# A change to a kernel

A Trainium2 kernel in raw Bass. Each change is traced through the code before it is run; then its result is given, and at the end why.

## The inputs

From the reference program:

~~~python
kernel_name = 'mk_prb_d1_jaxref_r4_1e84d6'
_drawn_inputs = setup_inputs
def setup_inputs(seed: int=0):
    np.random.seed(seed)
    _w = jnp.asarray
    def _L0_attn_setup():
        import jax, jax.numpy as jnp
        import numpy as np
        N_HEADS = 16
        HEAD_DIM = 64
        ROPE_THETA = 10000.0
        EPS = 1e-06
        def _rmsnorm(x, w):
            rms = jnp.sqrt(jnp.mean(jnp.square(x), axis=-1, keepdims=True) + EPS)
            return x / rms * w
        def _rope(x, cos, sin):
            x1, x2 = jnp.split(x, 2, axis=-1)
            return jnp.concatenate([x1 * cos - x2 * sin, x1 * sin + x2 * cos], axis=-1)
        key = jax.random.key(seed)
        ks = jax.random.split(key, 3)
        B, T, C = (2, 512, 256)
        x = jax.random.normal(ks[0], (B, T, C), dtype=jnp.float32)
        wqkv = jax.random.normal(ks[1], (3 * N_HEADS * HEAD_DIM, C), dtype=jnp.float32) * C ** (-0.5)
        wo = jax.random.normal(ks[2], (C, N_HEADS * HEAD_DIM), dtype=jnp.float32) * (N_HEADS * HEAD_DIM) ** (-0.5)
        q_norm_w = jnp.ones((HEAD_DIM,), dtype=jnp.float32)
        k_norm_w = jnp.ones((HEAD_DIM,), dtype=jnp.float32)
        return {'x': x, 'wqkv': wqkv, 'wo': wo, 'q_norm_w': q_norm_w, 'k_norm_w': k_norm_w}
    _L0_attn_in = _L0_attn_setup()
    def _L0_ffn_setup():
        import jax, jax.numpy as jnp
        import numpy as np
        B, S, H, E = (2, 2048, 256, 8)
        SCALE = 0.5
        key = jax.random.key(seed)
        k1, k2 = jax.random.split(key)
        x = jax.random.normal(k1, (B, S, H), dtype=jnp.float32)
        gate_w = jax.random.normal(k2, (E, H), dtype=jnp.float32) * 0.02
        coeff = SCALE * (1.0 + 0.05 * jnp.arange(E, dtype=jnp.float32))
        expert_w = coeff[:, None, None] * jnp.eye(H, dtype=jnp.float32)
        return {'x': x, 'gate_w': gate_w, 'expert_w': expert_w}
    _L0_ffn_in = _L0_ffn_setup()
    _d = {'L0_attn_x': _L0_attn_in['x'], 'L0_attn_wqkv': _L0_attn_in['wqkv'], 'L0_attn_wo': _L0_attn_in['wo'], 'L0_attn_q_norm_w': _L0_attn_in['q_norm_w'], 'L0_attn_k_norm_w': _L0_attn_in['k_norm_w'], 'L0_ffn_gate_w': _L0_ffn_in['gate_w'], 'L0_ffn_expert_w': _L0_ffn_in['expert_w']}
    _x0 = _d['L0_attn_x']
    _d['L0_attn_x'] = jax.random.normal(jax.random.fold_in(jax.random.key(seed), 1), (16, 512, 256), dtype=_x0.dtype)
    del _x0
    return _d
def setup_inputs(seed=0):
    import zlib
    import numpy as np
    out = dict(_drawn_inputs(seed))
    spreads = {'L0_attn_q_norm_w': (1.0, 0.6), 'L0_attn_k_norm_w': (1.0, 0.6)}
    factors = {}
    for name, (base, spread) in spreads.items():
        noise = np.random.default_rng([zlib.crc32(name.encode()), seed]).standard_normal(out[name].shape)
        drawn = base * np.exp(spread * noise) if base else spread * noise
        out[name] = jnp.asarray(drawn.astype(out[name].dtype))
    for name, factor in factors.items():
        out[name] = (out[name] * factor).astype(out[name].dtype)
    return out
~~~

## The kernel

This version passes the check below. Parts that the changes do not touch are left out, as marked.

~~~python
# ... lines 1 to 4 stand in the diff
from concourse.alu_op_type import AluOpType as ALU
ACT = mybir.ActivationFunctionType
AX = mybir.AxisListType
F32 = mybir.dt.float32
# ... lines 9 to 14 stand in the diff
HEADS_OF_PAIR = 2
PAIRS = HEADS // HEADS_OF_PAIR
SCALE = D ** -0.5
RMS_EPS = 1e-6
LN_EPS = 1e-5
# ... lines 20 to 30 stand in the diff
    def __call__(self, sem, by=1):
        self.n[sem] = self.n.get(sem, 0) + by
        return self.n[sem]
def block_program(nc, x, wqkv_t, wo_t, norm_w, rope_cos, rope_sin, expert_t, out):
    B, T, C = x.shape
    NT = T // P
    NC = C // P
# ... lines 38 to 44 stand in the diff
        def sb(name, shape, dt=F32):
            return ctx.enter_context(nc.sbuf_tensor(name, shape, dt))
# ... lines 47 to 53 stand in the diff
        nw = sb("nw", [P, 2, D])
# ... lines 55 to 67 stand in the diff
        ln_rstd = sb("ln_rstd", [P, NT])
# ... lines 69 to 75 stand in the diff
        qk_rot = sb("qk_rot", [P, NT, 2 * PW])
# ... lines 77 to 87 left out
        row_inv = sb("row_inv", [P, NT, 2, D])
# ... lines 89 to 94 stand in the diff
        ps_o = ctx.enter_context(nc.psum_tensor("ps_o", [P, 512], F32))
        s_consts_dve = sem("s_consts_dve")
        s_iota_dve = sem("s_iota_dve")
        s_pool_self = sem("s_pool_self")
# ... lines 99 to 104 left out
        s_x_free = sem("s_x_free")
# ... lines 106 to 109 left out
        s_xt_hi = sem("s_xt_hi")
        s_xt_lo = sem("s_xt_lo")
# ... lines 112 to 115 left out
        s_products = sem("s_products")
# ... lines 117 to 125 left out
        s_prob_t = sem("s_prob_t")
# ... lines 127 to 129 left out
        s_o = sem("s_o")
# ... lines 131 to 143 stand in the diff
            return u % PAIRS
        def batch_of(u):
            return u // PAIRS
        def gate_cols(u):
            return E if pair_of(u) == 0 else 0
        def tile(t):
            return slice(t * P, (t + 1) * P)
        def width(k):
# ... lines 152 to 176 stand in the diff
            cols = PAIRS * 3 * PW // 2
# ... lines 178 to 187 stand in the diff
                             (t_sin[:, :, 0, :], rope_sin)):
                sp.dma_start(dst, src).then_inc(s_consts_dve, 16)
            for n, (dst, src) in enumerate(weight_chunks()):
                if n >= 2:
# ... lines 192 to 223 stand in the diff
            def rotate(u, t):
                cos, sin, rot = [y.rearrange("p (h two d) -> p h two d", two=2, d=D // 2)
                                 for y in (qk_cos[:, t % 2, :], qk_sin[:, t % 2, :], qk_rot[:, t, :])]
                pool.wait_ge(s_products, NT * u + t + 1)
# ... lines 228 to 230 left out
            def scale(u, ts):
                pool.wait_ge(s_sums, NT * u + ts[-1] + 1)
                pool.tensor_tensor(rms_inv[:, ts[0]:ts[-1] + 1, :], ss[:, ts[0]:ts[-1] + 1, :], neg_half[:, :, :],
                                   ALU.pow).then_inc(s_pool_self, 1)
                pool.wait_ge(s_pool_self, seen(s_pool_self))
                for t in ts:
# ... lines 237 to 242 stand in the diff
                        pool.wait_ge(s_qk_t, 2 * (u + 1))
                    rotate(u + 1, 0)
                    rotate(u + 1, 1)
                    scale(u + 1, (0, 1))
                    rotate(u + 1, 2)
                    rotate(u + 1, 3)
# ... lines 249 to 254 stand in the diff
        @block.scalar
        def _(act):
# ... lines 257 to 263 stand in the diff
                n = NT * u + t
# ... lines 265 to 268 left out
                if gate:
                    act.activation(scores_g[:, t, :], ps_g[qkv_bank(u, t)][:, 0:E], ACT.Copy).then_inc(s_gate, 1)
                act.activation(v[:, u % 3, t, :], ps[:, 2 * PW:3 * PW], ACT.Copy).then_inc(s_v, 1)
            def take_qk(u):
                for n, dst in enumerate((k_t, q_t)):
                    act.wait_ge(s_qk_t, 2 * u + n + 1)
                    act.activation(dst[:, 0, :], ps_g[qk_bank(u, n)][:, :], ACT.Copy).then_inc(s_qk_hi, 1)
            def softmax(u, k):
                i, w, n = ITEMS[k], width(k), NT * u + k
                act.wait_ge(s_max, n + 1)
                for h in range(HEADS_OF_PAIR):
                    r = act.activation(prob[:, n % 2, h, 0:w], ps_s[:, h, 0:w], ACT.Exp, bias=neg_max[:, i, h:h + 1],
                                       scale=1.0, accum_out=row_sum[:, u % 2, i, h:h + 1])
                    r.then_inc(s_prob, 1)
            def take_pt(u, k):
                i, w = ITEMS[k], width(k)
                act.wait_ge(s_pt, NT * u + k + 1)
                act.activation(prob_t[:, :, 0:i + 1, tile(i)], ps_p[:, :, 0:w].rearrange("p h (j q) -> p h j q", q=P),
                               ACT.Copy).then_inc(s_prob_t, 1)
            def take_inverse(u):
                act.wait_ge(s_inv_ps, u + 1)
                if u >= 1:
                    act.wait_ge(s_o_n, u)
                act.activation(inv_t[:, :], ps_g[g_bank(u + 1, "inv")][:, :], ACT.Copy).then_inc(s_inv_t, 1)
# ... lines 293 to 299 stand in the diff
                    softmax(u, 0)
                if live(u + 1):
# ... lines 302 to 304 left out
                if live(u):
                    softmax(u, 1)
# ... lines 307 to 326 stand in the diff
        @block.tensor
        def _(pe):
            until = [(), (), ()]
            def bank(i, *released):
                for sem, n in until[i]:
                    pe.wait_ge(sem, n)
                until[i] = released
                return ps_g[i]
            def product(ps, lhs, rhs, parts):
                for c in parts:
                    for a, b in TERMS:
                        r = pe.matmul(ps, lhs(a, c), rhs(b, c), start=(c == parts[0] and (a, b) == TERMS[0]),
                                      stop=(c == parts[-1] and (a, b) == TERMS[-1]))
                return r
            def transpose_xn(b):
                pe.wait_ge(s_xn_pe, b + 1)
# ... lines 343 to 349 stand in the diff
                at = E - gate + pair_of(u) * 3 * PW
# ... lines 351 to 369 stand in the diff
                r.then_inc(s_proj, 1)
            def transpose_qk(u):
                pe.wait_ge(s_scaled, u + 1)
                for n in range(2):
                    ps = bank(qk_bank(u, n), (s_qk_lo, 2 * u + n + 1))
                    for t in range(NT):
                        r = pe.transpose(ps[:, tile(t)], qk_rot[:, t, tile(1 - n)], ident[:, :])
                    r.then_inc(s_qk_t, 1)
            def scores(u, k):
# ... lines 379 to 383 left out
                for m, (a, b) in enumerate(TERMS):
                    for h in range(HEADS_OF_PAIR):
                        rows = slice(h * D, (h + 1) * D)
                        pe.matmul(ps_s[:, h, 0:w], q_t[rows, a, tile(i)], k_t[rows, b, 0:w],
                                  start=(m == 0), stop=(m == 2))
                for h in range(HEADS_OF_PAIR):
                    r = pe.matmul(ps_s[:, h, tile(i)], ident_b[:, :], mask_b[:, :], start=False, stop=True,
                                  skip_group_check=True)
                r.then_inc(s_scores, 1)
            def transpose_probs(u, k):
                n = NT * u + k
                pe.wait_ge(s_prob, 2 * (n + 1))
                if n >= 1:
                    pe.wait_ge(s_prob_t, n)
                for h in range(HEADS_OF_PAIR):
# ... lines 399 to 414 stand in the diff
                for i in range(NT):
                    r = pe.transpose(ps[:, tile(i)], row_inv[:, i, :, :].rearrange("p h d -> p (h d)"),
# ... lines 417 to 422 stand in the diff
                    transpose_probs(u - 1, 3)
                if live(u + 1):
                    qkv(u + 1, 0)
                    qkv(u + 1, 1)
                    qkv(u + 1, 2)
# ... lines 428 to 456 stand in the diff
            for u in units:
                unit(u)
        @block.vector
        def _(dve):
            seen = Seen(dve)
            def own(r):
                r.then_inc(s_dve_self, 1)
                dve.wait_ge(s_dve_self, seen(s_dve_self))
            def row_stats(b):
# ... lines 466 to 470 left out
                for t in range(NT):
                    r = dve.bn_aggr(ln_mv[:, t, :], ln_stat[:, t, :])
                own(r)
# ... lines 474 to 492 stand in the diff
                    r = dve.max(top[:, t, :], scores_g[:, t, :])
                own(r)
                for t in range(NT):
# ... lines 496 to 504 stand in the diff
                if n >= 2:
                    dve.wait_ge(s_rot, n - 1)
                src = ps_g[qkv_bank(u, t)][:, gate:gate + 2 * PW].rearrange("p (n h d) -> p n h d", n=2, h=2)
# ... lines 508 to 510 left out
                r.then_inc(s_products, 1)
                dve.tensor_reduce(ss[:, t, :], qk_sq[:, t % 2, :, :], AX.X, ALU.add).then_inc(s_sums, 1)
            def take_qk(u):
                for n, dst in enumerate((k_t, q_t)):
                    dve.wait_ge(s_qk_hi, 2 * u + n + 1)
                    dve.tensor_tensor(dst[:, 1, :], ps_g[qk_bank(u, n)][:, :], dst[:, 0, :].bitcast(F32), ALU.subtract)\
                        .then_inc(s_qk_lo, 1)
            def row_max(u, k):
                i, w = ITEMS[k], width(k)
                dve.wait_ge(s_scores, NT * u + k + 1)
                dve.tensor_reduce(neg_max[:, i, :], ps_s[:, :, 0:w], AX.X, ALU.max, negate=True).then_inc(s_max, 1)
# ... lines 522 to 526 left out
            def normalise_o(u):
                dve.wait_ge(s_inv_t, u + 1)
                dve.wait_ge(s_o, u + 1)
                dve.tensor_tensor(o_n[:, :], ps_o[:, :], inv_t[:, :], ALU.mult).then_inc(s_o_n, 1)
            def take_o(u):
# ... lines 532 to 558 stand in the diff
                if live(u + 1):
# ... lines 560 to 562 left out
                if live(u):
# ... lines 564 to 575 stand in the diff
                    if pair_of(u) == STATS_PAIR:
# ... lines 577 to 592 stand in the diff
            own(dve.tensor_scalar(nw[:, 0, :], nw[:, 0, :], SCALE * D, None, ALU.mult))
            for table in (t_cos, t_sin):
                own(dve.tensor_copy(table[:, :, 1, :], table[:, :, 0, :]))
                for t in range(NT):
                    dve.tensor_tensor(table[:, t, :, :], table[:, t, :, :], nw[:, :, :], ALU.mult)
            for n, (dst, src) in enumerate(weight_chunks()):
                dve.wait_ge(w_loaded[n % 2], 16 * (n // 2 + 1))
                w = staged[:, (n % 2) * chunk:(n % 2) * chunk + src.free_size()]
                own(dve.tensor_copy(dst[:, 0, :], w))
# ... lines 602 to 607 stand in the diff
def rope_tables(T, half):
    f = np.float32
    expo = (np.arange(0, 2 * half, 2, dtype=f) / f(2 * half)).astype(np.float64)
    inv = (1.0 / (10000.0 ** expo).astype(f).astype(np.float64)).astype(f)
    ang = (np.arange(T, dtype=f)[:, None] * inv).astype(np.float64)
    return np.cos(ang).astype(f), np.sin(ang).astype(f)
def kernel(**inputs):
# ... lines 615 to 617 left out
    B, T, C = x.shape
# ... lines 619 to 621 left out
    wo_t = np.asarray(inputs["L0_attn_wo"]).reshape(C, PAIRS, 2 * D).transpose(2, 1, 0)
# ... lines 623 to 625 left out
    expert_t = np.asarray(inputs["L0_ffn_expert_w"]).reshape(-1, C, ncp, P).transpose(3, 2, 0, 1)
# ... lines 627 to 637 left out
    args = [nc.dram_tensor(k, a.shape, mybir.dt.from_np(a.dtype), kind="ExternalInput").ap() for k, a in arrays.items()]
    args.append(nc.dram_tensor("out", x.shape, F32, kind="ExternalOutput").ap())
# ... lines 640 to 642 left out
~~~

## The check

Each version is built for the chip and then run in the instruction-level simulator with its race detector on. The run must end, and the outputs must be finite and agree with the reference within bounds. A version can fail by a data race, a semaphore race, a deadlock, NaN or inf, wrong values, a read of memory that it has not written, or a refusal by the build. The simulator fills memory that was never written with NaN and refuses most reads of bytes that still belong to an earlier tile.

## Change 1, to the kernel above

~~~diff
--- before.py
+++ after.py
@@ -1,4 +1,5 @@
 from contextlib import ExitStack
+from functools import lru_cache
 import numpy as np
 import concourse.bass as bass
 from concourse import mybir
@@ -9,6 +10,7 @@
 F32R = mybir.dt.float32r
 BF16 = mybir.dt.bfloat16
 U32 = mybir.dt.uint32
+I32 = mybir.dt.int32
 P = 128
 HEADS = 16
 D = 64
@@ -20,11 +22,12 @@
 MASKED = -1e30
 TERMS = ((0, 0), (0, 1), (1, 0))
 ITEMS = (1, 3, 2, 0)
-USES = ("qkv0", "qkv1", "qkv2", "qkv3", "inv", "proj", "experts0", "xt0", "xt1", "kt", "qt", "experts1")
+GROUP = 2
 STATS_PAIR = 4
 NORM_PAIR = 5
 XT_PAIR = 6
 START_PAIR = 7
+CHOOSE_PAIR = 0
 class Seen:
     def __init__(self, eng):
         self.eng, self.n = eng, {}
@@ -38,7 +41,10 @@
     E = expert_t.shape[2]
     PW = 2 * D
     U = B * PAIRS
-    assert PW == P and E == PAIRS and C == 2 * P and T == 512
+    G = B // GROUP
+    GT = GROUP * NT
+    NS = GT + E - 1
+    assert PW == P and E == PAIRS and C == 2 * P and T == 512 and B % GROUP == 0 and GROUP == 2
     x_rows = x.rearrange("b (t p) c -> b p t c", p=P)
     out_rows = out.rearrange("b (t p) c -> b p t c", p=P)
     with ExitStack() as ctx:
@@ -47,7 +53,6 @@
         def sem(name):
             return ctx.enter_context(nc.semaphore(name))
         w_qkv = sb("w_qkv", [P, 2, NC, E + PAIRS * 3 * PW], F32R)
-        w_exp = sb("w_exp", [P, 2, NC, E, C], F32R)
         w_out = sb("w_out", [P, 2, PAIRS, C], F32R)
         t_cos = sb("t_cos", [P, NT, 2, D])
         t_sin = sb("t_sin", [P, NT, 2, D])
@@ -55,13 +60,17 @@
         ident = sb("ident", [P, P])
         ident_b = sb("ident_b", [P, P], BF16)
         mask_b = sb("mask_b", [P, P], BF16)
-        expert_no = sb("expert_no", [P, E])
-        expert_no_i = sb("expert_no_i", [P, E], mybir.dt.int32)
+        counts_i = sb("counts_i", [P, NS], I32)
+        tile_no = sb("tile_no", [P, NS])
+        thresholds = sb("thresholds", [P, GT])
+        tri_b = sb("tri_b", [P, P], BF16)
+        ones_b = sb("ones_b", [P, P], BF16)
+        before = sb("before", [P, E, E])
         neg_half = sb("neg_half", [P, 2, 4])
         xin = sb("xin", [P, NT, C])
-        xn = sb("xn", [P, NT, C])
-        acc = sb("acc", [P, 2, NT, C])
-        xn_t = sb("xn_t", [P, 2, 2, NC, T], F32R)
+        xn = sb("xn", [P, GROUP, NT, C])
+        acc = sb("acc", [P, 4, NT, C])
+        xn_t = sb("xn_t", [P, 2, NC, T], F32R)
         ln_stat = sb("ln_stat", [P, NT, 6])
         ln_mv = sb("ln_mv", [P, NT, 2])
         ln_ve = sb("ln_ve", [P, NT])
@@ -69,7 +78,25 @@
         top = sb("top", [P, NT, 8])
         top_i = sb("top_i", [P, NT, 8], U32)
         chosen = sb("chosen", [P, NT])
-        onehot = sb("onehot", [P, NT, E])
+        onehot = sb("onehot", [P, GT, E])
+        onehot_b = sb("onehot_b", [P, (GT + 1) * E], BF16)
+        rank = sb("rank", [P, GT + 1, E])
+        filled = sb("filled", [P, E, GT])
+        tiles_of_e = sb("tiles_of_e", [P, E])
+        earlier = sb("earlier", [P, E, E])
+        first_tile = sb("first_tile", [P, E])
+        end_tile = sb("end_tile", [P, E])
+        passed = sb("passed", [P, NS, E])
+        tile_expert = sb("tile_expert", [P, NS])
+        tile_expert_i = sb("tile_expert_i", [P, 2, NS], I32)
+        slot_of_e = sb("slot_of_e", [P, GT, E])
+        slot = sb("slot", [P, GT])
+        slot_i = sb("slot_i", [P, 2, GT], U32)
+        w_tile = sb("w_tile", [P, 2, 2, NC, C], F32R)
+        x_rows_s = sb("x_rows_s", [P, 2, C])
+        x_cols_s = sb("x_cols_s", [P, 2, 2, NC, P], F32R)
+        y_rows_s = sb("y_rows_s", [P, 2, C])
+        y_back = sb("y_back", [P, NT, C])
         scores_g = sb("scores_g", [P, NT, E])
         qk_cos = sb("qk_cos", [P, 2, 2 * PW])
         qk_sin = sb("qk_sin", [P, 2, 2 * PW])
@@ -89,6 +116,9 @@
         inv_t = sb("inv_t", [P, T])
         o_n = sb("o_n", [P, T])
         o_t = sb("o_t", [P, 2, 4, T], F32R)
+        w_dram = nc.dram_tensor("w_dram", [E, P, 2, NC, C], F32).ap()
+        x_dram = [nc.dram_tensor(f"x_dram{n}", [NS * P, C], F32).ap() for n in range(2)]
+        y_dram = [nc.dram_tensor(f"y_dram{n}", [NS * P, C], F32).ap() for n in range(2)]
         ps_g = [ctx.enter_context(nc.psum_tensor(f"ps_g{i}", [P, 512], F32)) for i in range(3)]
         ps_s = ctx.enter_context(nc.psum_tensor("ps_s", [P, 2, 512], F32))
         ps_p = ctx.enter_context(nc.psum_tensor("ps_p", [P, 2, 512], F32))
@@ -131,13 +161,33 @@
         s_o_n = sem("s_o_n")
         s_o_hi = sem("s_o_hi")
         s_o_lo = sem("s_o_lo")
+        s_onehot = sem("s_onehot")
+        s_rank = sem("s_rank")
+        s_rank_taken = sem("s_rank_taken")
+        s_slots = sem("s_slots")
+        s_x_zero = sem("s_x_zero")
+        s_zeroed = sem("s_zeroed")
+        s_scattered = sem("s_scattered")
+        s_xs_loaded = [sem(f"s_xs_loaded{i}") for i in range(2)]
+        s_w_tile = [sem(f"s_w_tile{i}") for i in range(2)]
+        s_we_loaded = [sem(f"s_we_loaded{i}") for i in range(2)]
+        s_we_split = sem("s_we_split")
+        s_we_stored = [sem(f"s_we_stored{i}") for i in range(2)]
+        s_wo_loaded = sem("s_wo_loaded")
+        s_wo_split = sem("s_wo_split")
+        s_xs_t = sem("s_xs_t")
+        s_xs_hi = sem("s_xs_hi")
+        s_xs_lo = sem("s_xs_lo")
         s_expert = sem("s_expert")
-        s_expert_added = sem("s_expert_added")
+        s_ys = sem("s_ys")
+        s_y_stored = [sem(f"s_y_stored{i}") for i in range(2)]
+        s_y_back = sem("s_y_back")
+        s_y_added = sem("s_y_added")
         s_proj = sem("s_proj")
         s_proj_added = sem("s_proj_added")
-        s_out_stored = sem("s_out_stored")
+        s_out_stored = [sem(f"s_out_stored{i}") for i in range(2)]
         block = ctx.enter_context(nc.Block())
-        units = range(-1, U + 3)
+        units = range(-1, U + 4)
         def live(u):
             return 0 <= u < U
         def pair_of(u):
@@ -152,25 +202,67 @@
             return (ITEMS[k] + 1) * P
         def turns_x(u):
             return pair_of(u) == XT_PAIR and 0 <= batch_of(u) and batch_of(u) + 1 < B
+        def ranks_in(u):
+            return batch_of(u) // GROUP if live(u) and u % (GROUP * PAIRS) == PAIRS else None
+        def slots_in(u):
+            return ranks_in(u - 1)
+        @lru_cache(None)
+        def sorted_tiles(u):
+            found = []
+            for g in range(G):
+                for s in range(NS):
+                    if u == (U - 5 + s // 3 if g == G - 1 else g * GROUP * PAIRS + 11 + s):
+                        found.append(g * NS + s)
+            return tuple(found)
+        def back_in(u):
+            for b in range(B):
+                g, half = divmod(b, GROUP)
+                if u == (U + half if g == G - 1 else g * GROUP * PAIRS + 27 + half):
+                    return b
+            return None
+        def added_in(u):
+            if u == U + 3:
+                return B - 1
+            b = back_in(u - 1)
+            return None if b == B - 1 else b
+        def projection(u):
+            if not 3 <= u < U + 3:
+                return None
+            return divmod(u - 3, 2)
+        @lru_cache(None)
+        def uses(u):
+            found = []
+            if live(u + 1):
+                found += ["qkv0", "qkv1", "qkv2", "qkv3"]
+            tiles = sorted_tiles(u)
+            found += [f"xs{i}" for i in tiles[0:2]]
+            if live(u - 1):
+                found += ["inv"]
+            found += [f"ex{i}" for i in tiles[0:1]] + [f"xs{i}" for i in tiles[2:3]] + [f"ex{i}" for i in tiles[1:3]]
+            if live(u + 1):
+                found += ["kt", "qt"]
+            if turns_x(u):
+                found += ["xt0", "xt1"]
+            if ranks_in(u) is not None:
+                found += ["rank"]
+            if projection(u):
+                found += ["proj"]
+            return tuple(found)
+        @lru_cache(None)
+        def uses_until(u):
+            return NC if u < 0 else uses_until(u - 1) + len(uses(u - 1))
         def g_bank(u, use):
-            at = 0
-            for n in range(-1, u):
-                at += len(USES) if turns_x(n) else len(USES) - 2
-            uses = USES if turns_x(u) else [n for n in USES if n not in ("xt0", "xt1")]
-            return (at + uses.index(use)) % 3
+            return (uses_until(u) + uses(u).index(use)) % 3
         def qkv_bank(u, t):
             return g_bank(u - 1, f"qkv{t}")
         def qk_bank(u, n):
             return g_bank(u - 1, ("kt", "qt")[n])
         def xt_bank(b, c):
             return g_bank((b - 1) * PAIRS + XT_PAIR, f"xt{c}") if b else c
-        def expert_bank(u, t):
-            return g_bank(u, f"experts{t // 2}")
-        def projection(u):
-            if not 3 <= u < U + 3:
-                return None
-            group, half = divmod(u - 3, 2)
-            return group, half, g_bank(u, "proj")
+        def tile_unit(i):
+            return next(u for u in units if i in sorted_tiles(u))
+        def loads(i):
+            return 16 * (i // 2 + 1)
         chunk = 2 * P * NT * 2
         staged = prob_t[:, :, :, :].rearrange("p a t n -> p (a t n)")
         def weight_chunks():
@@ -178,10 +270,8 @@
             for c in range(NC):
                 for at, n in ((0, E + cols), (E + cols, cols)):
                     yield w_qkv[:, :, c, at:at + n], wqkv_t[:, c, at:at + n]
-            for c in range(NC):
-                yield (w_exp[:, :, c, :, :].rearrange("p a e n -> p a (e n)"),
-                       expert_t[:, c, :, :].rearrange("p e n -> p (e n)"))
-            yield (w_out[:, :, :, :].rearrange("p a h n -> p a (h n)"), wo_t.rearrange("p h n -> p (h n)"))
+        wo_raw = acc[:, 2:4, :, :].rearrange("p a t (n c) -> p (a t n) c", c=C)
+        we_raw = y_back[:, :, :].rearrange("p (n k) c -> p n k c", n=2)
         @block.sync
         def _(sp):
             for dst, src in ((xin[:, :, :], x_rows[0]), (nw[:, :, :], norm_w), (t_cos[:, :, 0, :], rope_cos),
@@ -192,32 +282,81 @@
                     sp.wait_ge(s_w_free, n - 1)
                 at = (n % 2) * chunk
                 sp.dma_start(staged[:, at:at + src.free_size()], src).then_inc(w_loaded[n % 2], 16)
-            for b in range(B + 1):
-                if 0 < b:
-                    for half in range(2):
-                        rows = slice(2 * half, 2 * half + 2)
-                        sp.wait_ge(s_proj_added, PAIRS * (b - 1) + PAIRS - 1 + half)
-                        sp.dma_start(out_rows[b - 1][:, rows, :], acc[:, (b - 1) % 2, rows, :]).then_inc(s_out_stored, 16)
-                if b + 1 < B:
+            sp.dma_start(wo_raw, wo_t).then_inc(s_wo_loaded, 16)
+            sp.wait_ge(s_x_zero, 1)
+            for n in range(2):
+                sp.dma_start(x_dram[n].rearrange("(s p) c -> p s c", p=P),
+                             xn[:, 1, 0:1, :].to_broadcast([P, NS, C])).then_inc(s_zeroed, 16)
+            for e in range(2):
+                sp.dma_start(we_raw[:, e, :, :], expert_t[:, :, e, :]).then_inc(s_we_loaded[e], 16)
+            def fetch(i):
+                g, s = divmod(i, NS)
+                if i >= 2:
+                    sp.wait_ge(s_xs_t, i - 1)
+                    sp.wait_ge(s_expert, i - 1)
+                sp.wait_ge(s_scattered, 16 * GT * (g + 1))
+                sp.dma_start(x_rows_s[:, i % 2, :], x_dram[g % 2][s * P:(s + 1) * P, :]).then_inc(s_xs_loaded[i % 2], 16)
+                sp.wait_ge(s_slots, g + 1)
+                for n in range(2):
+                    sp.wait_ge(s_we_stored[n], 16 * E // 2)
+                e = sp.value_load(tile_expert_i[0:1, g % 2, s:s + 1], min_val=0, max_val=E - 1)
+                sp.dma_start(w_tile[:, i % 2, :, :, :].rearrange("p a c n -> p (a c n)").bitcast(F32),
+                             w_dram[bass.ds(e, 1), :, :, :, :].rearrange("e p a c n -> p (e a c n)"))\
+                    .then_inc(s_w_tile[i % 2], 16)
+            def store(i):
+                g, s = divmod(i, NS)
+                sp.wait_ge(s_ys, i + 1)
+                sp.dma_start(y_dram[g % 2][s * P:(s + 1) * P, :], y_rows_s[:, i % 2, :]).then_inc(s_y_stored[i % 2], 16)
+            def unit(u):
+                if 0 <= u < E:
+                    sp.wait_ge(s_we_split, u + 1)
+                    sp.dma_start(w_dram[u], w_tile[:, u % 2, :, :, :].bitcast(F32)).then_inc(s_we_stored[u % 2], 16)
+                    if u + 2 < E:
+                        sp.dma_start(we_raw[:, u % 2, :, :], expert_t[:, :, u + 2, :]).then_inc(s_we_loaded[u % 2], 16)
+                b = batch_of(u) + 1
+                if pair_of(u) == START_PAIR and b + 1 < B:
                     sp.wait_ge(s_x_free, b + 1)
                     sp.dma_start(xin[:, :, :], x_rows[b + 1]).then_inc(s_x_loaded, 16)
-            sp.wait_ge(s_out_stored, 16 * 2 * B)
+                if u == E:
+                    fetch(0)
+                    fetch(1)
+                for i in sorted_tiles(u):
+                    store(i)
+                    if i + 2 < G * NS:
+                        fetch(i + 2)
+                b = added_in(u)
+                if b is not None:
+                    sp.wait_ge(s_y_added, b + 1)
+                    sp.dma_start(out_rows[b], acc[:, b % 4, :, :]).then_inc(s_out_stored[b % 2], 16)
+            for u in units:
+                unit(u)
+            for n in range(2):
+                sp.wait_ge(s_out_stored[n], 16 * B // 2)
         @block.gpsimd
         def _(pool):
             seen = Seen(pool)
             pool.memset(ident[:, :], 0.0)
             pool.memset(ident_b[:, :], 0.0)
             pool.memset(mask_b[:, :], 0.0)
+            pool.memset(tri_b[:, :], 0.0)
+            pool.memset(ones_b[:, :], 1.0)
+            pool.memset(before[:, :, :], 0.0)
+            pool.memset(onehot_b[:, GT * E:], 0.0)
+            pool.memset(xn[:, 1, 0, :], 0.0).then_inc(s_x_zero, 1)
             pool.memset(neg_half[:, :, :], -0.5)
             pool.memset(qk_sq[:, :, :, D:D + 1], D * RMS_EPS)
-            pool.iota(expert_no_i[:, :], [[1, E]], base=0, channel_multiplier=0).then_inc(s_pool_self, 1)
+            pool.iota(counts_i[:, :], [[1, NS]], base=0, channel_multiplier=0).then_inc(s_pool_self, 1)
             pool.wait_ge(s_pool_self, seen(s_pool_self))
             for m in (ident, ident_b):
                 pool.affine_select(out=m[:, :], in_=m[:, :], compare_op=ALU.not_equal, fill=1.0,
                                    base=0, pattern=[[-1, P]], channel_multiplier=1)
             pool.affine_select(out=mask_b[:, :], in_=mask_b[:, :], compare_op=ALU.is_ge, fill=MASKED,
+                               base=0, pattern=[[-1, P]], channel_multiplier=1)
+            pool.affine_select(out=tri_b[:, :], in_=tri_b[:, :], compare_op=ALU.is_ge, fill=1.0,
                                base=0, pattern=[[-1, P]], channel_multiplier=1).then_inc(s_masks_pe, 1)
-            pool.tensor_copy(expert_no[:, :], expert_no_i[:, :]).then_inc(s_iota_dve, 1)
+            pool.affine_select(out=before[:, :, :], in_=before[:, :, :], compare_op=ALU.is_ge, fill=1.0,
+                               base=0, pattern=[[-1, E], [1, E]], channel_multiplier=0)
+            pool.tensor_copy(tile_no[:, :], counts_i[:, :]).then_inc(s_iota_dve, 1)
             def row_deviations(b):
                 pool.wait_ge(s_var_pool, b + 1)
                 pool.tensor_tensor(ln_rstd[:, :], ln_ve[:, :], neg_half[:, 0, :], ALU.pow).then_inc(s_rstd_dve, 1)
@@ -237,6 +376,23 @@
                     rot = qk_rot[:, t, :].rearrange("p (n d) -> p n d", d=D)
                     r = pool.tensor_tensor(rot, rot, rms_inv[:, t, :].unsqueeze(2).to_broadcast([P, 4, D]), ALU.mult)
                 return r
+            def scatter_rows(g):
+                pool.wait_ge(s_slots, g + 1)
+                if g == 0:
+                    pool.wait_ge(s_zeroed, 32)
+                for t in range(GT):
+                    pool.indirect_dma_start(x_dram[g % 2], bass.IndirectOffsetOnAxis(ap=slot_i[:, g % 2, t:t + 1], axis=0),
+                                            xn[:, t // NT, t % NT, :], None).then_inc(s_scattered, 16)
+            def gather_rows(b):
+                g, half = divmod(b, GROUP)
+                for n in range(2):
+                    pool.wait_ge(s_y_stored[n], 16 * ((NS * (g + 1) + 1 - n) // 2))
+                if b >= 1:
+                    pool.wait_ge(s_y_added, b)
+                for t in range(NT):
+                    at = slot_i[:, g % 2, half * NT + t:half * NT + t + 1]
+                    pool.indirect_dma_start(y_back[:, t, :], None, y_dram[g % 2],
+                                            bass.IndirectOffsetOnAxis(ap=at, axis=0)).then_inc(s_y_back, 16)
             def unit(u):
                 if live(u + 1):
                     if u >= 0:
@@ -249,6 +405,10 @@
                     scale(u + 1, (2, 3)).then_inc(s_scaled, 1)
                 if live(u) and pair_of(u) == STATS_PAIR and batch_of(u) + 1 < B:
                     row_deviations(batch_of(u) + 1)
+                if slots_in(u) is not None:
+                    scatter_rows(slots_in(u))
+                if back_in(u) is not None:
+                    gather_rows(back_in(u))
             row_deviations(0)
             for u in units:
                 unit(u)
@@ -257,7 +417,7 @@
             def take_xt(b):
                 for c in range(NC):
                     act.wait_ge(s_xt, NC * b + c + 1)
-                    act.activation(xn_t[:, b % 2, 0, c, :], ps_g[xt_bank(b, c)][:, :], ACT.Copy).then_inc(s_xt_hi, 1)
+                    act.activation(xn_t[:, 0, c, :], ps_g[xt_bank(b, c)][:, :], ACT.Copy).then_inc(s_xt_hi, 1)
             def take_qkv(u, t):
                 gate = gate_cols(u)
                 ps = ps_g[qkv_bank(u, t)][:, gate:]
@@ -293,7 +453,17 @@
             def take_o(u):
                 act.wait_ge(s_o_n, u + 1)
                 act.activation(o_t[:, 0, u % 4, :], o_n[:, :], ACT.Copy).then_inc(s_o_hi, 1)
+            def take_xs(u, i):
+                act.wait_ge(s_xs_t, i + 1)
+                act.activation(x_cols_s[:, i % 2, 0, :, :].rearrange("p c t -> p (c t)"), ps_g[g_bank(u, f"xs{i}")][:, 0:C],
+                               ACT.Copy).then_inc(s_xs_hi, 1)
+            def take_ys(u, i):
+                act.wait_ge(s_expert, i + 1)
+                if i >= 2:
+                    act.wait_ge(s_y_stored[i % 2], loads(i - 2))
+                act.activation(y_rows_s[:, i % 2, :], ps_g[g_bank(u, f"ex{i}")][:, 0:C], ACT.Copy).then_inc(s_ys, 1)
             def unit(u):
+                tiles = sorted_tiles(u)
                 if live(u - 1):
                     take_pt(u - 1, 3)
                 if live(u):
@@ -307,20 +477,32 @@
                     take_pt(u, 0)
                 if live(u + 1):
                     take_qkv(u + 1, 3)
+                for i in tiles[0:2]:
+                    take_xs(u, i)
+                if live(u):
+                    softmax(u, 2)
                 if live(u - 1):
                     take_inverse(u - 1)
                 if live(u):
-                    softmax(u, 2)
                     take_pt(u, 1)
                 if live(u - 1):
                     take_o(u - 1)
+                for i in tiles[0:1]:
+                    take_ys(u, i)
+                for i in tiles[2:3]:
+                    take_xs(u, i)
+                for i in tiles[1:2]:
+                    take_ys(u, i)
                 if live(u):
                     softmax(u, 3)
-                    take_pt(u, 2)
+                for i in tiles[2:3]:
+                    take_ys(u, i)
+                if live(u + 1):
+                    take_qk(u + 1)
                 if turns_x(u):
                     take_xt(batch_of(u) + 1)
-                if live(u + 1):
-                    take_qk(u + 1)
+                if live(u):
+                    take_pt(u, 2)
             take_xt(0)
             for u in units:
                 unit(u)
@@ -343,7 +525,7 @@
                 for c in range(NC):
                     ps = bank(xt_bank(b, c), (s_xt_lo, NC * b + c + 1))
                     for t in range(NT):
-                        r = pe.transpose(ps[:, tile(t)], xn[:, t, tile(c)], ident[:, :])
+                        r = pe.transpose(ps[:, tile(t)], xn[:, b % GROUP, t, tile(c)], ident[:, :])
                     r.then_inc(s_xt, 1)
             def qkv(u, t):
                 b, gate = batch_of(u), gate_cols(u)
@@ -351,19 +533,33 @@
                 if pair_of(u) == 0 and t == 0:
                     pe.wait_ge(s_xt_lo, NC * (b + 1))
                 n = NT * u + t
-                product(bank(qkv_bank(u, t), (s_products, n + 1))[:, 0:gate + 3 * PW], lambda a, c: xn_t[:, b % 2, a, c, tile(t)],
+                product(bank(qkv_bank(u, t), (s_products, n + 1))[:, 0:gate + 3 * PW], lambda a, c: xn_t[:, a, c, tile(t)],
                         lambda w, c: w_qkv[:, w, c, at:at + gate + 3 * PW], range(NC)).then_inc(s_qkv, 1)
-            def experts(u, ts):
-                b = batch_of(u)
-                ps = bank(expert_bank(u, ts[0]), (s_expert_added, NT * u + ts[-1] + 1))
-                for t in ts:
-                    r = product(ps[:, (t % 2) * C:(t % 2 + 1) * C], lambda a, c: xn_t[:, b % 2, a, c, tile(t)],
-                                lambda w, c: w_exp[:, w, c, pair_of(u), :], range(NC))
-                r.then_inc(s_expert, 1)
+            def transpose_xs(u, i):
+                pe.wait_ge(s_xs_loaded[i % 2], loads(i))
+                ps = bank(g_bank(u, f"xs{i}"), (s_xs_lo, i + 1))
+                for c in range(NC):
+                    r = pe.transpose(ps[:, tile(c)], x_rows_s[:, i % 2, tile(c)], ident[:, :])
+                r.then_inc(s_xs_t, 1)
+            def expert(u, i):
+                pe.wait_ge(s_xs_lo, i + 1)
+                pe.wait_ge(s_w_tile[i % 2], loads(i))
+                product(bank(g_bank(u, f"ex{i}"), (s_ys, i + 1))[:, 0:C], lambda a, c: x_cols_s[:, i % 2, a, c, :],
+                        lambda w, c: w_tile[:, i % 2, w, c, :], range(NC)).then_inc(s_expert, 1)
+            def ranks(u):
+                g, n = ranks_in(u), (GT + 1) * E
+                pe.wait_ge(s_onehot, GROUP * (g + 1))
+                ps = bank(g_bank(u, "rank"), (s_rank_taken, g + 1))
+                pe.matmul(ps[:, 0:n], tri_b[:, :], onehot_b[:, :], start=True, stop=False, skip_group_check=True)
+                for back in range(1, GT + 1):
+                    r = pe.matmul(ps[:, back * E:n], ones_b[:, :], onehot_b[:, 0:n - back * E], start=False,
+                                  stop=(back == GT), skip_group_check=True)
+                r.then_inc(s_rank, 1)
             def project(u):
-                group, half, i = projection(u)
+                group, half = projection(u)
                 pe.wait_ge(s_o_lo, 2 * group + 2)
-                ps = bank(i, (s_proj_added, u - 2))
+                pe.wait_ge(s_wo_split, pair_of(2 * group) + 2)
+                ps = bank(g_bank(u, "proj"), (s_proj_added, u - 2))
                 for t in (2 * half, 2 * half + 1):
                     r = product(ps[:, (t % 2) * C:(t % 2 + 1) * C], lambda a, n: o_t[:, a, (2 * group + n) % 4, tile(t)],
                                 lambda w, n: w_out[:, w, pair_of(2 * group + n), :], range(2))
@@ -399,16 +595,18 @@
                     for j in range(ITEMS[k] + 1):
                         r = pe.transpose(ps_p[:, h, tile(j)], prob[:, n % 2, h, tile(j)], ident[:, :])
                 r.then_inc(s_pt, 1)
-            def values(u):
-                pe.wait_ge(s_prob_t, NT * (u + 1))
-                if u >= 1:
-                    pe.wait_ge(s_o_n, u)
-                for j in range(NT):
+            def values(u, js):
+                if js[0] == 0:
+                    pe.wait_ge(s_prob_t, NT * (u + 1))
+                    if u >= 1:
+                        pe.wait_ge(s_o_n, u)
+                for j in js:
                     for h in range(HEADS_OF_PAIR):
                         rows = slice(h * D, (h + 1) * D)
                         r = pe.matmul(ps_o[rows, j * P:], v[:, u % 3, j, rows], prob_t[:, h, j, j * P:],
                                       start=(j == 0), stop=(j == NT - 1), skip_group_check=True)
-                r.then_inc(s_o, 1)
+                if js[-1] == NT - 1:
+                    r.then_inc(s_o, 1)
             def transpose_inverse(u):
                 pe.wait_ge(s_inv, u + 1)
                 ps = bank(g_bank(u + 1, "inv"), (s_inv_t, u + 1))
@@ -417,6 +615,7 @@
                                      ident[:, :])
                 r.then_inc(s_inv_ps, 1)
             def unit(u):
+                tiles = sorted_tiles(u)
                 if live(u):
                     scores(u, 0)
                 if live(u - 1):
@@ -428,29 +627,38 @@
                 if live(u):
                     scores(u, 1)
                 if live(u - 1):
-                    values(u - 1)
+                    values(u - 1, (0, 1))
                 if live(u):
                     transpose_probs(u, 0)
                 if live(u + 1):
                     qkv(u + 1, 3)
-                if live(u - 1):
-                    transpose_inverse(u - 1)
+                for i in tiles[0:2]:
+                    transpose_xs(u, i)
                 if live(u):
                     scores(u, 2)
                     transpose_probs(u, 1)
+                if live(u - 1):
+                    values(u - 1, (2, 3))
+                    transpose_inverse(u - 1)
+                for i in tiles[0:1]:
+                    expert(u, i)
+                for i in tiles[2:3]:
+                    transpose_xs(u, i)
+                for i in tiles[1:2]:
+                    expert(u, i)
+                if live(u):
+                    scores(u, 3)
+                    transpose_probs(u, 2)
+                for i in tiles[2:3]:
+                    expert(u, i)
+                if live(u + 1):
+                    transpose_qk(u + 1)
+                if turns_x(u):
+                    transpose_xn(batch_of(u) + 1)
+                if ranks_in(u) is not None:
+                    ranks(u)
                 if projection(u):
                     project(u)
-                if live(u):
-                    experts(u, (0, 1))
-                if live(u):
-                    scores(u, 3)
-                    transpose_probs(u, 2)
-                if turns_x(u):
-                    transpose_xn(batch_of(u) + 1)
-                if live(u + 1):
-                    transpose_qk(u + 1)
-                if live(u):
-                    experts(u, (2, 3))
             pe.wait_ge(s_masks_pe, 1)
             transpose_xn(0)
             pe.wait_ge(s_weights_pe, 1)
@@ -474,19 +682,23 @@
                 dve.tensor_scalar(ln_ve[:, :], ln_mv[:, :, 1], LN_EPS, None, ALU.add).then_inc(s_var_pool, 1)
             def normalise_x(b):
                 dve.wait_ge(s_rstd_dve, b + 1)
+                if b == 1:
+                    dve.wait_ge(s_zeroed, 32)
+                if b >= GROUP:
+                    dve.wait_ge(s_scattered, 16 * GT * (b // GROUP))
                 for t in range(NT):
-                    r = dve.tensor_scalar(xn[:, t, :], xin[:, t, :], ln_mv[:, t, 0:1], ln_rstd[:, t:t + 1],
+                    r = dve.tensor_scalar(xn[:, b % GROUP, t, :], xin[:, t, :], ln_mv[:, t, 0:1], ln_rstd[:, t:t + 1],
                                           ALU.subtract, ALU.mult)
                 r.then_inc(s_xn_pe, 1)
             def take_xt(b):
                 for c in range(NC):
                     dve.wait_ge(s_xt_hi, NC * b + c + 1)
-                    dve.tensor_tensor(xn_t[:, b % 2, 1, c, :], ps_g[xt_bank(b, c)][:, :],
-                                      xn_t[:, b % 2, 0, c, :].bitcast(F32), ALU.subtract).then_inc(s_xt_lo, 1)
+                    dve.tensor_tensor(xn_t[:, 1, c, :], ps_g[xt_bank(b, c)][:, :],
+                                      xn_t[:, 0, c, :].bitcast(F32), ALU.subtract).then_inc(s_xt_lo, 1)
             def start_rows(b):
-                if b >= 2:
-                    dve.wait_ge(s_out_stored, 16 * 2 * (b - 1))
-                dve.tensor_tensor(acc[:, b % 2, :, :], xin[:, :, :], xn[:, :, :], ALU.add).then_inc(s_x_free, 1)
+                if b >= 4:
+                    dve.wait_ge(s_out_stored[b % 2], loads(b - 4))
+                dve.tensor_tensor(acc[:, b % 4, :, :], xin[:, :, :], xn[:, b % GROUP, :, :], ALU.add).then_inc(s_x_free, 1)
             def choose(b):
                 dve.wait_ge(s_gate, NT * (b + 1))
                 for t in range(NT):
@@ -496,9 +708,57 @@
                     r = dve.max_index(top_i[:, t, :], top[:, t, :], scores_g[:, t, :])
                 own(r)
                 own(dve.tensor_copy(chosen[:, :], top_i[:, :, 0]))
+                at = b % GROUP * NT
                 for t in range(NT):
-                    r = dve.tensor_scalar(onehot[:, t, :], expert_no[:, :], chosen[:, t:t + 1], None, ALU.is_equal)
+                    r = dve.tensor_scalar(onehot[:, at + t, :], tile_no[:, 0:E], chosen[:, t:t + 1], None, ALU.is_equal)
                 own(r)
+                dve.tensor_copy(onehot_b[:, at * E:(at + NT) * E], onehot[:, at:at + NT, :].rearrange("p t e -> p (t e)"))\
+                    .then_inc(s_onehot, 1)
+            def take_rank(u):
+                g = ranks_in(u)
+                dve.wait_ge(s_rank, g + 1)
+                dve.tensor_copy(rank[:, :, :].rearrange("p t e -> p (t e)"), ps_g[g_bank(u, "rank")][:, 0:(GT + 1) * E])\
+                    .then_inc(s_rank_taken, 1)
+            def find_slots(g):
+                dve.wait_ge(s_rank_taken, g + 1)
+                own(dve.tensor_tensor(filled[:, :, :], rank[:, GT, :].unsqueeze(2).to_broadcast([P, E, GT]),
+                                      thresholds[:, :].unsqueeze(1).to_broadcast([P, E, GT]), ALU.is_gt))
+                own(dve.tensor_reduce(tiles_of_e[:, :], filled[:, :, :], AX.X, ALU.add))
+                own(dve.tensor_tensor(earlier[:, :, :], before[:, :, :], tiles_of_e[:, :].unsqueeze(1).to_broadcast([P, E, E]),
+                                      ALU.mult))
+                own(dve.tensor_reduce(first_tile[:, :], earlier[:, :, :], AX.X, ALU.add))
+                own(dve.tensor_tensor(end_tile[:, :], first_tile[:, :], tiles_of_e[:, :], ALU.add))
+                own(dve.tensor_tensor(passed[:, :, :], tile_no[:, :].unsqueeze(2).to_broadcast([P, NS, E]),
+                                      end_tile[:, :].unsqueeze(1).to_broadcast([P, NS, E]), ALU.is_ge))
+                own(dve.tensor_reduce(tile_expert[:, :], passed[:, :, :], AX.X, ALU.add))
+                own(dve.tensor_scalar(tile_expert[:, :], tile_expert[:, :], float(E - 1), None, ALU.min))
+                dve.tensor_copy(tile_expert_i[:, g % 2, :], tile_expert[:, :])
+                own(dve.scalar_tensor_tensor(slot_of_e[:, :, :], first_tile[:, :].unsqueeze(1).to_broadcast([P, GT, E]),
+                                             float(P), rank[:, 0:GT, :], ALU.mult, ALU.add))
+                own(dve.tensor_tensor(slot_of_e[:, :, :], slot_of_e[:, :, :], onehot[:, :, :], ALU.mult))
+                own(dve.tensor_reduce(slot[:, :], slot_of_e[:, :, :], AX.X, ALU.add))
+                dve.tensor_copy(slot_i[:, g % 2, :], slot[:, :]).then_inc(s_slots, 1)
+            def take_xs(u, i):
+                dve.wait_ge(s_xs_hi, i + 1)
+                dve.tensor_tensor(x_cols_s[:, i % 2, 1, :, :].rearrange("p c t -> p (c t)"),
+                                  ps_g[g_bank(u, f"xs{i}")][:, 0:C],
+                                  x_cols_s[:, i % 2, 0, :, :].rearrange("p c t -> p (c t)").bitcast(F32), ALU.subtract)\
+                    .then_inc(s_xs_lo, 1)
+            def add_experts(b):
+                dve.wait_ge(s_y_back, 16 * NT * (b + 1))
+                dve.wait_ge(s_proj_added, PAIRS * (b + 1))
+                dve.tensor_tensor(acc[:, b % 4, :, :], acc[:, b % 4, :, :], y_back[:, :, :], ALU.add).then_inc(s_y_added, 1)
+            def split_weights(n):
+                dve.wait_ge(s_wo_loaded, 16)
+                own(dve.tensor_copy(w_out[:, 0, n, :], wo_raw[:, n, :]))
+                dve.tensor_tensor(w_out[:, 1, n, :], wo_raw[:, n, :], w_out[:, 0, n, :].bitcast(F32), ALU.subtract)\
+                    .then_inc(s_wo_split, 1)
+                dve.wait_ge(s_we_loaded[n % 2], loads(n))
+                if n >= 2:
+                    dve.wait_ge(s_we_stored[n % 2], loads(n - 2))
+                own(dve.tensor_copy(w_tile[:, n % 2, 0, :, :], we_raw[:, n % 2, :, :]))
+                dve.tensor_tensor(w_tile[:, n % 2, 1, :, :], we_raw[:, n % 2, :, :], w_tile[:, n % 2, 0, :, :].bitcast(F32),
+                                  ALU.subtract).then_inc(s_we_split, 1)
             def rope_products(u, t):
                 n, gate = NT * u + t, gate_cols(u)
                 dve.wait_ge(s_v, n + 1)
@@ -532,27 +792,22 @@
                 dve.wait_ge(s_o_hi, u + 1)
                 dve.tensor_tensor(o_t[:, 1, u % 4, :], o_n[:, :], o_t[:, 0, u % 4, :].bitcast(F32), ALU.subtract)\
                     .then_inc(s_o_lo, 1)
-            def take_experts(u, ts):
-                b = batch_of(u)
-                dve.wait_ge(s_expert, 2 * u + ts[0] // 2 + 1)
-                if projection(u):
-                    dve.wait_ge(s_proj_added, u - 2)
-                for t in ts:
-                    dve.scalar_tensor_tensor(acc[:, b % 2, t, :], ps_g[expert_bank(u, t)][:, (t % 2) * C:(t % 2 + 1) * C],
-                                             onehot[:, t, pair_of(u):pair_of(u) + 1], acc[:, b % 2, t, :],
-                                             ALU.mult, ALU.add).then_inc(s_expert_added, 1)
             def take_projection(u):
-                group, half, i = projection(u)
-                b = batch_of(2 * group)
+                group, half = projection(u)
+                b, i = batch_of(2 * group), g_bank(u, "proj")
                 rows = slice(2 * half, 2 * half + 2)
                 dve.wait_ge(s_proj, u - 2)
-                dve.tensor_tensor(acc[:, b % 2, rows, :], ps_g[i][:, :].rearrange("p (t c) -> p t c", c=C),
-                                  acc[:, b % 2, rows, :], ALU.add).then_inc(s_proj_added, 1)
+                if u >= 5:
+                    dve.wait_ge(s_proj_added, u - 4)
+                dve.tensor_tensor(acc[:, b % 4, rows, :], ps_g[i][:, :].rearrange("p (t c) -> p t c", c=C),
+                                  acc[:, b % 4, rows, :], ALU.add).then_inc(s_proj_added, 1)
             def unit(u):
+                tiles = sorted_tiles(u)
                 if live(u):
                     row_max(u, 0)
+                if projection(u - 1):
+                    take_projection(u - 1)
                 if live(u - 1):
-                    take_experts(u - 1, (2, 3))
                     invert_sums(u - 1)
                 if pair_of(u) == START_PAIR and batch_of(u) + 1 < B:
                     start_rows(batch_of(u) + 1)
@@ -564,12 +819,12 @@
                     row_max(u, 1)
                 if live(u + 1):
                     rope_products(u + 1, 3)
+                for i in tiles[0:2]:
+                    take_xs(u, i)
                 if live(u):
                     row_max(u, 2)
-                    if pair_of(u) == 0:
+                    if pair_of(u) == CHOOSE_PAIR:
                         choose(batch_of(u))
-                if projection(u):
-                    take_projection(u)
                 if live(u - 1):
                     normalise_o(u - 1)
                 if live(u) and batch_of(u) + 1 < B:
@@ -577,16 +832,24 @@
                         row_stats(batch_of(u) + 1)
                     if pair_of(u) == NORM_PAIR:
                         normalise_x(batch_of(u) + 1)
-                if live(u):
-                    take_experts(u, (0, 1))
+                if slots_in(u) is not None:
+                    find_slots(slots_in(u))
+                for i in tiles[2:3]:
+                    take_xs(u, i)
                 if live(u):
                     row_max(u, 3)
+                if live(u + 1):
+                    take_qk(u + 1)
+                if turns_x(u):
+                    take_xt(batch_of(u) + 1)
+                if ranks_in(u) is not None:
+                    take_rank(u)
                 if live(u - 1):
                     take_o(u - 1)
-                if turns_x(u):
-                    take_xt(batch_of(u) + 1)
-                if live(u + 1):
-                    take_qk(u + 1)
+                if 0 <= u < E:
+                    split_weights(u)
+                if added_in(u) is not None:
+                    add_experts(added_in(u))
             dve.wait_ge(s_consts_dve, 64)
             row_stats(0)
             normalise_x(0)
@@ -602,6 +865,7 @@
                 dve.tensor_tensor(dst[:, 1, :], w, dst[:, 0, :].bitcast(F32), ALU.subtract).then_inc(s_w_free, 1)
             dve.drain().then_inc(s_weights_pe, 1)
             dve.wait_ge(s_iota_dve, 1)
+            dve.tensor_scalar(thresholds[:, :], tile_no[:, 0:GT], float(P), None, ALU.mult)
             take_xt(0)
             for u in units:
                 unit(u)
~~~

### Trace

1. Hunks in order.
- Imports, `I32`, `GROUP`, `CHOOSE_PAIR`; G = 8, GT = 8, NS = 15 (B = 16, NT = 4, E = 8, U = 128).
- SBUF: `w_exp` and `expert_no` go; `xn` gains a group axis, `acc` has 4 slots, `xn_t` one; routing tables, `w_tile`, `x_rows_s`, `x_cols_s`, `y_rows_s`, `y_back` come; DRAM `w_dram`, `x_dram`, `y_dram`.
- New semaphores; `units` runs to U + 3.
- Schedule helpers; `g_bank` is rebuilt on `uses`.
- SP: `wo_raw`/`we_raw` staging, zeroing, `fetch`, `store`, output store.
- Pool: new constants, `scatter_rows`, `gather_rows`.
- ACT: `take_xs`, `take_ys`, new order.
- PE: `transpose_xs`, `expert`, `ranks`, split `values`, `s_wo_split` wait in `project`.
- DVE: `take_rank`, `find_slots`, `take_xs`, `add_experts`, `split_weights`, moved `take_projection`, `thresholds`.

2. Space. Removed per partition: `w_exp` 32 KiB, half of `xn_t` 8 KiB. Added: `xn` 4, `acc` 8, `w_tile` 8, `x_rows_s` 2, `x_cols_s` 4, `y_rows_s` 2, `y_back` 4 KiB, tables under 4 KiB. SBUF shrinks by about 5 KiB. PSUM is unchanged; `ranks` writes 72 columns of one bank.

3. Schedule. `ranks_in` fires at u = 16g + 8, `slots_in` at 16g + 9, tiles of group g < 7 at 16g + 11 … 16g + 25, `back_in` at 16g + 27 and 28, `added_in` at 16g + 28 and 29. Group 7: ranks 120, slots 121, tiles at 123–127 three a unit, gathers at 128 and 129, adds at 129 and 131.

4. Banks. PE order in a unit: qkv0–3, xs, xs, inv, ex, xs, ex, ex, kt, qt, xt0, xt1, rank, proj. This equals the list in `uses`, so `bank` rotates 0, 1, 2 and each use waits for the release three uses back. Unit 123: inv waits `s_products` of qkv3, first ex waits `s_xs_lo` of the first xs, kt waits `s_xs_lo` of the third; each release is issued in ACT/DVE at a matching place. qkv0 of u + 1 waits kt or later of unit u, released in unit u; the proj bank is released by `take_projection(u - 1)` early in the next DVE unit, after `row_max(u, 0)`, whose scores PE issues first. No cycle.

5. Can SP stall on its early fetch? At u = 8, `fetch(0)` waits `s_scattered` ≥ 128, raised by Pool at unit 9. The scatter needs `xn` of batch 1, and `x_rows[1]` loads at u = −1, since `pair_of(-1)` = 7 and b = 0; `x_rows[2]` loads at u = 7. At unit 24 (i = 13) `fetch(15)` waits scatter g = 1 at unit 25, which needs no SP work beyond the load at unit 15 or 23; `store(14)` follows, and `take_ys` of tile 14 waits only `loads(12)`. Last group: `fetch(105)` at 120, `fetch(106)` at 121, and `fetch(i + 2)` waits `s_expert` ≥ i + 1, which PE issues before the xs that needs the fetch. SP advances.

6. Counts. `s_wo_split` reaches 8; the largest wait is `pair_of(6) + 2` = 8, at unit 9, after split 7. `s_we_stored[n]` ends at 64 = `16 * E // 2`. `gather_rows` for g = 0 waits 16·8 and 16·7: tiles 0–14 hold 8 even and 7 odd. `s_out_stored` ends at 128 each.

7. Do DMA semaphores meet partial counts? The Trainium skill, DMA: Bandwidth & Descriptors, warns that DMAs in flight on one semaphore can fill each other's count. `s_scattered` is waited only at 128(g + 1); scatter g + 1 waits `s_slots`, which follows `normalise_x(2g + 2)` and its wait on the full count. `s_y_back`: gather b + 1 waits `s_y_added`. `s_we_loaded[u % 2]` reloads after `s_we_split` u + 1; `s_we_stored` restores after split n, which waited `loads(n - 2)`. `s_out_stored[b % 2]`: `start_rows(4)` at unit 31 waits 16; store 0 issued at 28, store 2 needs the add at 44. `s_y_stored` is guarded by `take_ys`. Each wait has one meaning.

8. `wo_raw` aliases `acc[:, 2:4]`. The last read is split 7 at unit 7; `start_rows(2)` writes at unit 15 on the same engine, with many waited `own` steps between. `we_raw` aliases `y_back`: first gather at 27 follows `s_y_stored`, far behind split 7. `w_tile` is rewritten by `fetch(0)` after both `s_we_stored` waits.

9. `xn`. Zero source `xn[:, 1, 0]`: memset, `s_x_zero`, DMA, `s_zeroed` 32, then `normalise_x(1)`. `normalise_x(2)` at unit 13 waits scatter 0; `normalise_x(3)` at 21 waits the same 128, enough because scatter 0 read both halves; scatter 1 comes at 25. `xn_t` single: xt of batch b + 1 in unit 8b + 6 follows the last qkv(8b + 7) on PE, and ACT's write waits `s_xt`, signalled by a later PE instruction; matmuls complete in program order.

10. `acc` accumulation. Projections of batch b run at 8b + 3 … 8b + 10, taken one unit later; counts 8b + 1 … 8b + 8. `s_proj_added` ≥ u − 4 is the previous add to the same rows. Batch 15 finishes at DVE unit 131, before `add_experts(15)` in that unit. `start_rows(b + 4)` for b = 0 at 31 follows store at 28; b = 1 at 39 follows 29.

11. DRAM reuse. Scatter g + 2 (unit 16g + 41) overwrites `x_dram[g % 2]`: its slots follow PE ranks, after the xs transposes of group g that waited the fetches. `store` of group g + 2 follows DVE `s_xs_lo`, after `add_experts` of group g waited the gathers. Padding rows are zero or old finite rows; all 15 `y_dram` tiles are written. `slot_i[g % 2]` is rewritten only after those same waits.

12. Same-engine neighbours in `find_slots`. `tensor_copy(tile_expert_i…)` has no increment, yet two `own` waits follow before `s_slots`. `rank` read waits `s_rank_taken`. `onehot` rewrite in `choose(2g + 2)` follows `own` reads. `thresholds` is read units later. `before` on Pool has no increment of its own; `s_iota_dve` comes from the next Pool instruction, and each core runs its partitions in order. `ident`/`mask_b` rest likewise on `s_masks_pe` moved to `tri_b`. How the detector treats such same-engine chains the Trainium skill does not say.

13. Values. `tri_b[p, j]` = 1 where p < j gives the exclusive count inside a tile; `ones_b` matmuls add earlier tiles; block GT is zero-fed and collects totals. The first matmul starts the bank, the rest accumulate on set bits, exact in fp32. `before[e, e']` = 1 where e' < e. Tiles needed: at most 8 + 7 = 15 = NS. Slots are unique, as the scatter requires. Expert id is clamped to 7.

14. Legality. Indirect DMAs issue from Pool, both sides F32; `w_tile` is bitcast to F32, so no cast on SP. The zeroing DMA repeats only its source. Each DVE op has one PSUM input. Whether the builder accepts DMA-written float32r operands or `value_load` on SP is not visible.

15. No fault was found on any schedule. The riskiest new access is SP's `value_load` of `tile_expert_i`, closed by `sp.wait_ge(s_slots, g + 1)` with the `own` waits before it; next is the builder's treatment of the bitcast `w_tile`. The forecast is a pass.

Verdict before the run: it passes the check (chance of passing: 60 in 100).

### Result

The version passed the check. It also gave the right result on a Trainium2 chip.

## Why change 1 passed

A near version failed with a semaphore race:

~~~text
SemaphoreRace: DVE (I-33696) waits for semaphore $168 s_out_stored >= 16, which can be met by SP (I-528) (incremented it to 16) and also by SP (I-553) (incremented it to 32): on hardware the wait may pass after either.
~~~

From that version to this one:

~~~diff
--- before.py
+++ after.py
@@ -186,5 +186,5 @@
         s_proj = sem("s_proj")
         s_proj_added = sem("s_proj_added")
-        s_out_stored = sem("s_out_stored")
+        s_out_stored = [sem(f"s_out_stored{i}") for i in range(2)]
         block = ctx.enter_context(nc.Block())
         units = range(-1, U + 4)
@@ -328,8 +328,9 @@
                 if b is not None:
                     sp.wait_ge(s_y_added, b + 1)
-                    sp.dma_start(out_rows[b], acc[:, b % 4, :, :]).then_inc(s_out_stored, 16)
+                    sp.dma_start(out_rows[b], acc[:, b % 4, :, :]).then_inc(s_out_stored[b % 2], 16)
             for u in units:
                 unit(u)
-            sp.wait_ge(s_out_stored, 16 * B)
+            for n in range(2):
+                sp.wait_ge(s_out_stored[n], 16 * B // 2)
         @block.gpsimd
         def _(pool):
@@ -697,5 +698,5 @@
             def start_rows(b):
                 if b >= 4:
-                    dve.wait_ge(s_out_stored, 16 * (b - 3))
+                    dve.wait_ge(s_out_stored[b % 2], loads(b - 4))
                 dve.tensor_tensor(acc[:, b % 4, :, :], xin[:, :, :], xn[:, b % GROUP, :, :], ALU.add).then_inc(s_x_free, 1)
             def choose(b):
@@ -797,4 +798,6 @@
                 rows = slice(2 * half, 2 * half + 2)
                 dve.wait_ge(s_proj, u - 2)
+                if u >= 5:
+                    dve.wait_ge(s_proj_added, u - 4)
                 dve.tensor_tensor(acc[:, b % 4, rows, :], ps_g[i][:, :].rearrange("p (t c) -> p t c", c=C),
                                   acc[:, b % 4, rows, :], ALU.add).then_inc(s_proj_added, 1)
~~~

The easiest place to break is the output store. `added_in` issues the stores of batches 0 and 1 in neighbouring SP units, 28 and 29, and store 1 waits only `s_y_added` ≥ 2, so both can be in flight when `start_rows(4)` at unit 31 overwrites `acc[:, 0]`. The near version put both on one semaphore and waited `16 * (b - 3)` = 16. The message names that wait: `s_out_stored >= 16`, met by the SP increment to 16 or the one to 32: stores 0 and 1, SP's first two increments of it.

The rule comes from the message and from the Trainium skill, DMA: Bandwidth & Descriptors: a later DMA's engines can fill a shared count before the earlier DMA has landed, so transfers that are in flight together but waited for separately need separate semaphores.

This version increments `s_out_stored[b % 2]` and waits `dve.wait_ge(s_out_stored[b % 2], loads(b - 4))`. For b = 4 that is 16 on semaphore 0; its next increment, store 2, waits `s_y_added` ≥ 3, raised by DVE at unit 44, after that wait at unit 31. For b = 5 the wait is at 39 and store 3's add at 45. The diff also adds a wait on `s_proj_added` in `take_projection`; the message does not concern it.

The kernel before the change also used one semaphore. There `16 * 2 * (b - 1)` counted both half stores, and the next store needed projections issued on DVE after the wait.

The trace in hindsight. Step 7 decided it: the wait of 16 at unit 31, store 0 at 28, store 2 behind the add at 44 all recount correctly. Step 5 has one false number: "the load at unit 15 or 23"; SP loads `x_rows[b + 1]` with b = `batch_of(u) + 1`, so batch 2 loads at unit 7 and batch 3 at 15. Scatter 1 also stands behind `fetch(14)` at SP unit 23, since DVE's `take_xs` of tile 14 comes before `find_slots(1)` in unit 25. The conclusion stands, because both come before unit 24. Step 4's "kt or later" is false for the first units: no unit before 3 has a proj, so qkv0 of unit u + 1 waits qkv3 for u = −1 and 0, and inv for u = 1 and 2; these too are released in unit u. Step 12 miscounts: three `own` waits, not two, stand between the `tile_expert_i` copy and `s_slots`. Step 4's releases through `s_products`, and the waits inside `scores`, rest partly on left-out lines. The run settles the doubts of steps 12 and 14: the build accepted `value_load` on SP and the bitcast `w_tile`, and the detector accepted the Pool and DVE chains.

To carry over. When a change reschedules DMA stores so that two can be in flight on one semaphore, check for each wait below the final count that every transfer beyond those it counts is issued only after the wait has passed, or only after the transfers it counts have completed; otherwise make the wait count every transfer that can be in flight, or give those transfers separate semaphores.
